# Cross-attention pipeline: the schedule of the score-maximum scan units across trips, with the buffer of partial maxima doubled

A Trainium2 kernel in raw Bass, reviewed for correctness before it was run.

## The reference

~~~python
import numpy as np
import jax
import jax.numpy as jnp
def _softmax(x, axis=-1):
    return jax.nn.softmax(x, axis=axis)
def _gelu(x):
    return jax.nn.gelu(x, approximate=True)
def _silu(x):
    return jax.nn.silu(x)
def _sigmoid(x):
    return jax.nn.sigmoid(x)
def _layernorm(x, axis=-1, eps=1e-05):
    m = jnp.mean(x, axis=axis, keepdims=True)
    v = jnp.var(x, axis=axis, keepdims=True)
    return (x - m) / jnp.sqrt(v + eps)
def _scatter_add(tgt, idx, src, axis=0):
    return tgt.at[idx].add(src)
def _segment_sum(src, seg, n):
    return jax.ops.segment_sum(src, seg, n)
kernel_name = 'mk_xattn_seq_d2_seqx_r8_dc13a5'
def setup_inputs(seed: int=0):
    np.random.seed(seed)
    _w = jnp.asarray
    def _rec_inputs():
        import jax
        import jax.numpy as jnp
        _rk = jax.random.key(seed)
        x = -0.0001951 + 1 * jax.random.normal(jax.random.fold_in(_rk, 1), (32, 56, 128), jnp.float32)
        _lenS = 56 - jax.random.randint(jax.random.fold_in(_rk, 7), (32,), 0, max(1, 56 // 4) + 1, jnp.int32)
        _lenS2 = 1500 - jax.random.randint(jax.random.fold_in(_rk, 8), (32,), 0, max(1, 1500 // 4) + 1, jnp.int32)
        _ctx_1024P = jax.random.normal(jax.random.fold_in(_rk, 11), (32, 16, 128), jnp.float32)
        _ctx_1024c = jax.random.dirichlet(jax.random.fold_in(_rk, 511), 0.3 * jnp.ones((16,), jnp.float32), (32, 1500))
        _ctx_1024t = jnp.einsum('bsk,bkd->bsd', _ctx_1024c, _ctx_1024P)
        _ctx_1024t = _ctx_1024t * jax.lax.rsqrt(jnp.mean(jnp.square(_ctx_1024t)) + 1e-12) * 0.953939
        ctx_1024 = -4.82715e-05 + 0.999928 * (_ctx_1024t + 0.3 * jax.random.normal(jax.random.fold_in(_rk, 611), (32, 1500, 128), jnp.float32))
        _validS = jnp.arange(56)[None, :] < _lenS[:, None]
        _validS2 = jnp.arange(1500)[None, :] < _lenS2[:, None]
        _causal = jnp.tril(jnp.ones((56, 56), dtype=bool))
        mask_BxS_bf0 = jnp.logical_not(jnp.ones((32, 56), dtype=bool))
        return (x, ctx_1024, mask_BxS_bf0)
    x, ctx_1024, mask_BxS_bf0 = _rec_inputs()
    def _L0_xattn_setup():
        import jax, jax.numpy as jnp
        import numpy as np
        B, T, J, C, H = (16, 56, 56, 128, 16)
        HD = C // H
        NEG_INF = float('-inf')
        def _layernorm(x, g, b, eps=1e-05):
            mu = jnp.mean(x, axis=-1, keepdims=True)
            var = jnp.var(x, axis=-1, keepdims=True)
            return (x - mu) * jax.lax.rsqrt(var + eps) * g + b
        def _heads(x):
            Bv, S, _ = x.shape
            return x.reshape(Bv, S, H, HD).transpose(0, 2, 1, 3)
        def _merge(x):
            Bv, _, S, _ = x.shape
            return x.transpose(0, 2, 1, 3).reshape(Bv, S, C)
        def _forward(tgt, src, sa_wqkv, sa_wproj, sa_bproj, ed_wkv, ed_wq, ed_wproj, ed_bproj, ff_w1, ff_b1, ff_w2, ff_b2, ln1_g, ln1_b, ln2_g, ln2_b, ln3_g, ln3_b, tgt_padding_mask):
            scale = C ** (-0.5)
            x = _layernorm(tgt, ln1_g, ln1_b)
            qkv = x @ sa_wqkv
            q, k, v = (_heads(t) for t in jnp.split(qkv, 3, axis=-1))
            wei = jnp.einsum('bhtd,bhsd->bhts', q, k) * scale
            causal = jnp.tril(jnp.ones((T, T), bool))
            wei = jnp.where(causal[None, None], wei, NEG_INF)
            wei = jnp.where(tgt_padding_mask[:, None, None, :], NEG_INF, wei)
            wei = jax.nn.softmax(wei, axis=-1)
            sa_out = _merge(jnp.einsum('bhts,bhsd->bhtd', wei, v)) @ sa_wproj + sa_bproj
            result = tgt + sa_out
            xq = _layernorm(result, ln2_g, ln2_b)
            xs = _layernorm(src, ln2_g, ln2_b)
            kv = xs @ ed_wkv
            k2, v2 = (_heads(t) for t in jnp.split(kv, 2, axis=-1))
            q2 = _heads(xq @ ed_wq)
            wei2 = jnp.einsum('bhtd,bhjd->bhtj', q2, k2) * scale
            wei2 = jax.nn.softmax(wei2, axis=-1)
            ed_out = _merge(jnp.einsum('bhtj,bhjd->bhtd', wei2, v2)) @ ed_wproj + ed_bproj
            result = result + ed_out
            h = jax.nn.relu(_layernorm(tgt, ln3_g, ln3_b) @ ff_w1 + ff_b1)
            result = result + (h @ ff_w2 + ff_b2)
            return result
        key = jax.random.key(seed)
        ks = jax.random.split(key, 16)
        s = 0.02
        return {'tgt': jax.random.normal(ks[0], (B, T, C), jnp.float32), 'src': jax.random.normal(ks[1], (B, J, C), jnp.float32), 'sa_wqkv': jax.random.normal(ks[2], (C, 3 * C), jnp.float32) * s, 'sa_wproj': jax.random.normal(ks[3], (C, C), jnp.float32) * s, 'sa_bproj': jnp.zeros((C,), jnp.float32), 'ed_wkv': jax.random.normal(ks[4], (C, 2 * C), jnp.float32) * s, 'ed_wq': jax.random.normal(ks[5], (C, C), jnp.float32) * s, 'ed_wproj': jax.random.normal(ks[6], (C, C), jnp.float32) * s, 'ed_bproj': jnp.zeros((C,), jnp.float32), 'ff_w1': jax.random.normal(ks[7], (C, 4 * C), jnp.float32) * s, 'ff_b1': jnp.zeros((4 * C,), jnp.float32), 'ff_w2': jax.random.normal(ks[8], (4 * C, C), jnp.float32) * s, 'ff_b2': jnp.zeros((C,), jnp.float32), 'ln1_g': jnp.ones((C,), jnp.float32), 'ln1_b': jnp.zeros((C,), jnp.float32), 'ln2_g': jnp.ones((C,), jnp.float32), 'ln2_b': jnp.zeros((C,), jnp.float32), 'ln3_g': jnp.ones((C,), jnp.float32), 'ln3_b': jnp.zeros((C,), jnp.float32), 'tgt_padding_mask': jnp.zeros((B, T), bool)}
    _L0_xattn_all = _L0_xattn_setup()
    _L0_xattn_in = {k: v for k, v in _L0_xattn_all.items() if k in ('sa_wqkv', 'sa_wproj', 'sa_bproj', 'ed_wkv', 'ed_wq', 'ed_wproj', 'ed_bproj', 'ff_w1', 'ff_b1', 'ff_w2', 'ff_b2', 'ln1_g', 'ln1_b', 'ln2_g', 'ln2_b', 'ln3_g', 'ln3_b')}
    del _L0_xattn_all
    def _L1_xattn_setup():
        import jax, jax.numpy as jnp
        import numpy as np
        B, N, DIM = (2, 256, 128)
        HEADS, DH = (16, 64)
        SEG = 64
        NPM = 16
        NM = 16
        DFF = int(DIM * 4 * 2 / 3)
        EPS = 1.1920929e-07
        def rms_norm(x, w):
            return x * jax.lax.rsqrt(jnp.mean(x * x, axis=-1, keepdims=True) + EPS) * w
        key = jax.random.key(seed)
        ks = jax.random.split(key, 10)
        p = lambda i, shape: jax.random.normal(ks[i], shape, jnp.float32) * 0.02
        return {'x': jax.random.normal(ks[0], (B, N, DIM), jnp.float32), 'mem_out': jax.random.normal(ks[1], (B, N, DIM), jnp.float32), 'attn_norm_w': jnp.ones((DIM,), jnp.float32), 'to_qkv_w': p(2, (DIM, 3 * HEADS * DH)), 'to_out_w': p(3, (HEADS * DH, DIM)), 'persist_mem': jax.random.normal(ks[4], (HEADS, NPM, DH), jnp.float32), 'mem_pool_norm_w': jnp.ones((DIM,), jnp.float32), 'to_mem_tokens_w': p(5, (DIM, DIM)), 'ff_norm_w': jnp.ones((DIM,), jnp.float32), 'ff_w1': p(6, (DIM, 2 * DFF)), 'ff_b1': jnp.zeros((2 * DFF,), jnp.float32), 'ff_w2': p(7, (DFF, DIM)), 'ff_b2': jnp.zeros((DIM,), jnp.float32)}
    _L1_xattn_all = _L1_xattn_setup()
    _L1_xattn_in = {k: v for k, v in _L1_xattn_all.items() if k in ('attn_norm_w', 'to_qkv_w', 'to_out_w', 'persist_mem', 'mem_pool_norm_w', 'to_mem_tokens_w', 'ff_norm_w', 'ff_w1', 'ff_b1', 'ff_w2', 'ff_b2')}
    del _L1_xattn_all
    return {'x': x, 'ctx_1024': ctx_1024, 'mask_BxS_bf0': mask_BxS_bf0, 'L0_xattn_sa_wqkv': _L0_xattn_in['sa_wqkv'], 'L0_xattn_sa_wproj': _L0_xattn_in['sa_wproj'], 'L0_xattn_sa_bproj': _L0_xattn_in['sa_bproj'], 'L0_xattn_ed_wkv': _L0_xattn_in['ed_wkv'], 'L0_xattn_ed_wq': _L0_xattn_in['ed_wq'], 'L0_xattn_ed_wproj': _L0_xattn_in['ed_wproj'], 'L0_xattn_ed_bproj': _L0_xattn_in['ed_bproj'], 'L0_xattn_ff_w1': _L0_xattn_in['ff_w1'], 'L0_xattn_ff_b1': _L0_xattn_in['ff_b1'], 'L0_xattn_ff_w2': _L0_xattn_in['ff_w2'], 'L0_xattn_ff_b2': _L0_xattn_in['ff_b2'], 'L0_xattn_ln1_g': _L0_xattn_in['ln1_g'], 'L0_xattn_ln1_b': _L0_xattn_in['ln1_b'], 'L0_xattn_ln2_g': _L0_xattn_in['ln2_g'], 'L0_xattn_ln2_b': _L0_xattn_in['ln2_b'], 'L0_xattn_ln3_g': _L0_xattn_in['ln3_g'], 'L0_xattn_ln3_b': _L0_xattn_in['ln3_b'], 'L1_xattn_attn_norm_w': _L1_xattn_in['attn_norm_w'], 'L1_xattn_to_qkv_w': _L1_xattn_in['to_qkv_w'], 'L1_xattn_to_out_w': _L1_xattn_in['to_out_w'], 'L1_xattn_persist_mem': _L1_xattn_in['persist_mem'], 'L1_xattn_mem_pool_norm_w': _L1_xattn_in['mem_pool_norm_w'], 'L1_xattn_to_mem_tokens_w': _L1_xattn_in['to_mem_tokens_w'], 'L1_xattn_ff_norm_w': _L1_xattn_in['ff_norm_w'], 'L1_xattn_ff_w1': _L1_xattn_in['ff_w1'], 'L1_xattn_ff_b1': _L1_xattn_in['ff_b1'], 'L1_xattn_ff_w2': _L1_xattn_in['ff_w2'], 'L1_xattn_ff_b2': _L1_xattn_in['ff_b2']}
def reference(x, ctx_1024, mask_BxS_bf0, L0_xattn_sa_wqkv, L0_xattn_sa_wproj, L0_xattn_sa_bproj, L0_xattn_ed_wkv, L0_xattn_ed_wq, L0_xattn_ed_wproj, L0_xattn_ed_bproj, L0_xattn_ff_w1, L0_xattn_ff_b1, L0_xattn_ff_w2, L0_xattn_ff_b2, L0_xattn_ln1_g, L0_xattn_ln1_b, L0_xattn_ln2_g, L0_xattn_ln2_b, L0_xattn_ln3_g, L0_xattn_ln3_b, L1_xattn_attn_norm_w, L1_xattn_to_qkv_w, L1_xattn_to_out_w, L1_xattn_persist_mem, L1_xattn_mem_pool_norm_w, L1_xattn_to_mem_tokens_w, L1_xattn_ff_norm_w, L1_xattn_ff_w1, L1_xattn_ff_b1, L1_xattn_ff_w2, L1_xattn_ff_b2):
    import jax
    import jax.numpy as jnp
    def _L0_xattn_ref(tgt, src, sa_wqkv, sa_wproj, sa_bproj, ed_wkv, ed_wq, ed_wproj, ed_bproj, ff_w1, ff_b1, ff_w2, ff_b2, ln1_g, ln1_b, ln2_g, ln2_b, ln3_g, ln3_b, tgt_padding_mask):
        import jax, jax.numpy as jnp
        import numpy as np
        B, T, J, C, H = (16, 56, 56, 128, 16)
        HD = C // H
        NEG_INF = float('-inf')
        def _layernorm(x, g, b, eps=1e-05):
            mu = jnp.mean(x, axis=-1, keepdims=True)
            var = jnp.var(x, axis=-1, keepdims=True)
            return (x - mu) * jax.lax.rsqrt(var + eps) * g + b
        def _heads(x):
            Bv, S, _ = x.shape
            return x.reshape(Bv, S, H, HD).transpose(0, 2, 1, 3)
        def _merge(x):
            Bv, _, S, _ = x.shape
            return x.transpose(0, 2, 1, 3).reshape(Bv, S, C)
        def _forward(tgt, src, sa_wqkv, sa_wproj, sa_bproj, ed_wkv, ed_wq, ed_wproj, ed_bproj, ff_w1, ff_b1, ff_w2, ff_b2, ln1_g, ln1_b, ln2_g, ln2_b, ln3_g, ln3_b, tgt_padding_mask):
            scale = C ** (-0.5)
            x = _layernorm(tgt, ln1_g, ln1_b)
            qkv = x @ sa_wqkv
            q, k, v = (_heads(t) for t in jnp.split(qkv, 3, axis=-1))
            wei = jnp.einsum('bhtd,bhsd->bhts', q, k) * scale
            causal = jnp.tril(jnp.ones((T, T), bool))
            wei = jnp.where(causal[None, None], wei, NEG_INF)
            wei = jnp.where(tgt_padding_mask[:, None, None, :], NEG_INF, wei)
            wei = jax.nn.softmax(wei, axis=-1)
            sa_out = _merge(jnp.einsum('bhts,bhsd->bhtd', wei, v)) @ sa_wproj + sa_bproj
            result = tgt + sa_out
            xq = _layernorm(result, ln2_g, ln2_b)
            xs = _layernorm(src, ln2_g, ln2_b)
            kv = xs @ ed_wkv
            k2, v2 = (_heads(t) for t in jnp.split(kv, 2, axis=-1))
            q2 = _heads(xq @ ed_wq)
            wei2 = jnp.einsum('bhtd,bhjd->bhtj', q2, k2) * scale
            wei2 = jax.nn.softmax(wei2, axis=-1)
            ed_out = _merge(jnp.einsum('bhtj,bhjd->bhtd', wei2, v2)) @ ed_wproj + ed_bproj
            result = result + ed_out
            h = jax.nn.relu(_layernorm(tgt, ln3_g, ln3_b) @ ff_w1 + ff_b1)
            result = result + (h @ ff_w2 + ff_b2)
            return result
        return _forward(tgt, src, sa_wqkv, sa_wproj, sa_bproj, ed_wkv, ed_wq, ed_wproj, ed_bproj, ff_w1, ff_b1, ff_w2, ff_b2, ln1_g, ln1_b, ln2_g, ln2_b, ln3_g, ln3_b, tgt_padding_mask)
    def _L1_xattn_ref(x, mem_out, attn_norm_w, to_qkv_w, to_out_w, persist_mem, mem_pool_norm_w, to_mem_tokens_w, ff_norm_w, ff_w1, ff_b1, ff_w2, ff_b2):
        import jax, jax.numpy as jnp
        import numpy as np
        B, N, DIM = (2, 256, 128)
        HEADS, DH = (16, 64)
        SEG = 64
        NPM = 16
        NM = 16
        DFF = int(DIM * 4 * 2 / 3)
        EPS = 1.1920929e-07
        def rms_norm(x, w):
            return x * jax.lax.rsqrt(jnp.mean(x * x, axis=-1, keepdims=True) + EPS) * w
        b, n, _ = x.shape
        split_heads = lambda t: t.reshape(b, -1, HEADS, DH).transpose(0, 2, 1, 3)
        pooled = rms_norm(mem_out.mean(axis=1), mem_pool_norm_w)
        mem_tok = jnp.broadcast_to((pooled @ to_mem_tokens_w)[:, None, :], (b, NM, DIM))
        _, k_c, v_c = jnp.split(mem_tok @ to_qkv_w, 3, axis=-1)
        k_extra, v_extra = (split_heads(k_c), split_heads(v_c))
        xn = rms_norm(x, attn_norm_w)
        q, k, v = jnp.split(xn @ to_qkv_w, 3, axis=-1)
        q, k, v = (split_heads(q), split_heads(k), split_heads(v))
        pos = jnp.arange(n)
        inv = 1.0 / 10000.0 ** (jnp.arange(0, DH, 2, dtype=jnp.float32) / DH)
        ang = jnp.repeat(pos[:, None].astype(jnp.float32) * inv[None, :], 2, axis=-1)
        cos, sin = (jnp.cos(ang), jnp.sin(ang))
        def rope(t):
            z = t.reshape(t.shape[:-1] + (-1, 2))
            rh = jnp.stack([-z[..., 1], z[..., 0]], axis=-1).reshape(t.shape)
            return t * cos + rh * sin
        q, k = (rope(q), rope(k))
        pm = jnp.broadcast_to(persist_mem[None], (b, HEADS, NPM, DH))
        kf = jnp.concatenate([k_extra, pm, k], axis=2)
        vf = jnp.concatenate([v_extra, pm, v], axis=2)
        P = NPM + NM
        ki = jnp.arange(kf.shape[2])[None, :]
        qi = pos[:, None]
        causal = qi >= ki - P
        seg = qi // SEG == (ki - P) // SEG
        mask = causal & seg | (ki < P)
        scores = jnp.einsum('bhid,bhjd->bhij', q, kf) * DH ** (-0.5)
        scores = jnp.where(mask[None, None], scores, -1e+30)
        probs = jax.nn.softmax(scores, axis=-1)
        o = jnp.einsum('bhij,bhjd->bhid', probs, vf)
        attn_out = o.transpose(0, 2, 1, 3).reshape(b, n, HEADS * DH) @ to_out_w
        x = x + attn_out
        h = rms_norm(x, ff_norm_w) @ ff_w1 + ff_b1
        a, g = jnp.split(h, 2, axis=-1)
        x = x + jax.nn.silu(g) * a @ ff_w2 + ff_b2
        return x
    x = _L0_xattn_ref(x, ctx_1024, L0_xattn_sa_wqkv, L0_xattn_sa_wproj, L0_xattn_sa_bproj, L0_xattn_ed_wkv, L0_xattn_ed_wq, L0_xattn_ed_wproj, L0_xattn_ed_bproj, L0_xattn_ff_w1, L0_xattn_ff_b1, L0_xattn_ff_w2, L0_xattn_ff_b2, L0_xattn_ln1_g, L0_xattn_ln1_b, L0_xattn_ln2_g, L0_xattn_ln2_b, L0_xattn_ln3_g, L0_xattn_ln3_b, mask_BxS_bf0)
    x = _L1_xattn_ref(x, ctx_1024, L1_xattn_attn_norm_w, L1_xattn_to_qkv_w, L1_xattn_to_out_w, L1_xattn_persist_mem, L1_xattn_mem_pool_norm_w, L1_xattn_to_mem_tokens_w, L1_xattn_ff_norm_w, L1_xattn_ff_w1, L1_xattn_ff_b1, L1_xattn_ff_w2, L1_xattn_ff_b2)
    return x
_drawn_inputs = setup_inputs
def setup_inputs(seed=0):
    import zlib
    import numpy as np
    out = dict(_drawn_inputs(seed))
    spreads = {'L0_xattn_sa_bproj': (0.0, 0.1),
     'L0_xattn_ed_bproj': (0.0, 0.1),
     'L0_xattn_ff_b1': (0.0, 0.1),
     'L0_xattn_ff_b2': (0.0, 0.1),
     'L0_xattn_ln1_g': (1.0, 0.6),
     'L0_xattn_ln1_b': (0.0, 0.8),
     'L0_xattn_ln2_g': (1.0, 0.6),
     'L0_xattn_ln2_b': (0.0, 0.8),
     'L0_xattn_ln3_g': (1.0, 0.6),
     'L0_xattn_ln3_b': (0.0, 0.8),
     'L1_xattn_attn_norm_w': (1.0, 0.6),
     'L1_xattn_mem_pool_norm_w': (1.0, 0.6),
     'L1_xattn_ff_norm_w': (1.0, 0.6),
     'L1_xattn_ff_b1': (0.0, 0.8),
     'L1_xattn_ff_b2': (0.0, 0.1)}
    factors = {'L0_xattn_sa_wqkv': 3.559,
     'L0_xattn_sa_wproj': 3.525,
     'L0_xattn_ed_wq': 200.0,
     'L1_xattn_to_mem_tokens_w': 5.988,
     'L1_xattn_ff_w1': 4.641,
     'L1_xattn_ff_w2': 4.566}
    for name, (base, spread) in spreads.items():
        noise = np.random.default_rng([zlib.crc32(name.encode()), seed]).standard_normal(out[name].shape)
        drawn = base * np.exp(spread * noise) if base else spread * noise
        out[name] = jnp.asarray(drawn.astype(out[name].dtype))
    for name, factor in factors.items():
        out[name] = (out[name] * factor).astype(out[name].dtype)
    return out
~~~

## The kernel before

This version passed the check below.

Parts that the change does not touch are left out, as marked.

~~~python
from contextlib import ExitStack
import numpy as np
import concourse.bass as bass
from concourse import mybir
F32 = mybir.dt.float32
F16 = mybir.dt.float16
BF16 = mybir.dt.bfloat16
I32 = mybir.dt.int32
ALU = mybir.AluOpType
ACT = mybir.ActivationFunctionType
AX = mybir.AxisListType
B, T, C = 32, 56, 128
J = 1500
H0, D0 = 16, 8
H1, D1 = 16, 64
NPAIR = B // 2
TP = 64
KT, KP = 12, 125
KEY = 128
JP = KT * KEY
FF0 = 512
U = 4
DFF, DFFP = 341, 384
PREFIX, NM = 32, 16
# ... lines 25 to 47 left out
CONST_WIDTH = 128 + 16 + 2 + 2 + 64 + NK1 + 64 + 64 + 1
def program(nc, dram):
    ctx = ExitStack()
    with ctx:
        def sb(name, shape, dt=F32):
            return ctx.enter_context(nc.sbuf_tensor(name + "_sb", shape, dt))
        def sem(name):
            return ctx.enter_context(nc.semaphore(name))
        ps_a = ctx.enter_context(nc.psum_tensor("ps_a", [128, 1024], F32))
        ps_b = ctx.enter_context(nc.psum_tensor("ps_b", [128, 1024], F32))
        ps_c = ctx.enter_context(nc.psum_tensor("ps_c", [128, 1024], F32))
        ps_d = ctx.enter_context(nc.psum_tensor("ps_d", [128, 1024], F32))
# ... lines 60 to 75 left out
        NJ = H1 // 2
# ... lines 77 to 88 left out
        def sbe(name, shape, dt=F32):
            return early.enter_context(nc.sbuf_tensor(name + "_sb", shape, dt))
# ... lines 91 to 100 left out
        def sbm(name, shape, dt=F32):
            return self_only.enter_context(nc.sbuf_tensor(name + "_sb", shape, dt))
# ... lines 103 to 141 left out
        per = dict(context_in=16, sums_ready=1, pool_done=1, pooled=1, st_ready=1, stats_ready=1, z_ready=3, t_done=3, xs_ready=3,
                   k_done=3, khigh_ready=3, klow_ready=3, keys_in=144, v_done=3, values_ready=3,
                   scan_done=12, best_ready=12, neg_ready=1, neg_t_done=1,
                   shift_ready=1, shift_in=32, scores_done=12, probs_ready=12, pv_done=12, o_read=1,
                   o_t_done=1, o_rows_ready=1, o_rows_t_done=1, on_ready=1)
        Q = {n: context_in if n == "context_in" else [sem(f"cross_{n}{r}") for r in range(3)] if n.endswith("_in") else sem("cross_" + n) for n in per}
        ln_chain, sum_chain, cleared = sem("ln_chain"), sem("sum_chain"), sem("cleared")
        NLN = 9
# ... lines 150 to 180 left out
        with self_only, ExitStack() as p1:
            def sb1(name, shape, dt=F32):
                return p1.enter_context(nc.sbuf_tensor(name + "_sb", shape, dt))
# ... lines 184 to 206 left out
            NIT = NPAIR // U
# ... lines 208 to 211 left out
            S = {n: sem("self_" + n) for n in names}
            A = {n: sem("rows_" + n) for n in ("z_ready", "zt_done", "xn3_ready", "xn1_ready", "r1_ready", "z2_ready", "z2t_done",
                                               "xq_ready", "q2_done", "q_high", "q_high_out", "q_low_out")}
            dve1, ln_rows = sem("dve1"), sem("ln_rows")
            NL = U + 2 + 2 + 1
# ... lines 217 to 220 left out
            with nc.Block() as block:
# ... lines 222 to 430 left out
                def _(ve):
                    link, _ = chain(ve, ln_rows, 0, 0)
                    def layernorm(out, x, done):
                        for n in range(NPAIR):
                            ins = nc.vector.bn_stats(stats[:, n, :], x[:, n, :])
                        link(ins)
                        for n in range(NPAIR):
                            ins = nc.vector.bn_aggr(meanvar[:, n, :], stats[:, n, :])
                        link(ins)
                        rsqrt(ve, link, rstd[:], meanvar[:, :, 1], newton[:], EPS0)
                        for n in range(NPAIR):
                            ins = nc.vector.tensor_scalar(out[:, n, :], x[:, n, :], meanvar[:, n, 0:1], rstd[:, n:n + 1],
                                                          ALU.subtract, ALU.mult)
                            if n % U == U - 1:
                                ins.then_inc(A[done], 1)
                    ve.wait_ge(x_loaded, 48)
                    layernorm(z, x_all, "z_ready")
                    ve.wait_ge(loaded, n_loads)
                    for q in range(NIT):
                        ve.wait_ge(A["xn3_ready"], q + 1)
                        nc.vector.tensor_scalar(xn[:, q, 0, :], banks[q], cols[:, 0:1], cols[:, 1:2], ALU.mult,
                                                ALU.add).then_inc(A["xn1_ready"], 1)
                    link(nc.vector.tensor_tensor(b_rest[:], rows0[:, 1, :], rows0[:, 2, :], ALU.add))
                    link(nc.vector.tensor_copy(mask0[:], pad_word))
                    link(nc.vector.tensor_scalar(mask0[:], mask0[:], -1e30, None, ALU.mult))
                    link(nc.vector.tensor_tensor(mask0[:], mask0[:],
                                                 causal0.unsqueeze(1).broadcast_to([128, NPAIR, TP]), ALU.add))
                    ve.sem_inc(S["down_read"], 1)
                    with ve.Fori(0, NIT) as i:
                        wait = waiter1(ve, i)
                        link, ends = chain(ve, dve1, i * NL, NL)
                        x4 = x_all[:].rearrange("p (i u) c -> p i u c", u=U)[:, i, :, :]
                        r4 = r1[:].rearrange("p (i u) c -> p i u c", u=U)[:, i, :, :]
                        wait("k0_ready")
                        for u in (0, 1):
                            for b2 in range(2):
                                ins = nc.vector.tensor_tensor(
                                    k_wide[u][:, b2, :, :],
                                    k0[:, 128 * u + 64 * b2:128 * u + 64 * b2 + 64].unsqueeze(1).broadcast_to([128, H0, TP]),
                                    own_head.unsqueeze(2).broadcast_to([128, H0, TP]), ALU.mult)
                            ins.then_inc(S["k_ready"], 1)
                        wait("v_done")
                        nc.vector.tensor_tensor(v_wide[:].rearrange("p n c h d -> p (n c) h d"),
                                                ps_d[:, :].rearrange("p (n h d) -> p n h d", h=2, d=D0),
                                                own_half.unsqueeze(1).unsqueeze(3).broadcast_to([128, 16 * U, 2, D0]),
                                                ALU.mult).then_inc(S["v_ready"], 1)
                        for u in range(U):
                            wait("s0_done", u + 1)
                            link(nc.vector.tensor_tensor(s0[u][:], (ps_a, ps_c)[u % 2][:, :].rearrange("p (h s) -> p h s", h=H0),
                                                         mask0[:].rearrange("p (i u) s -> p i u s", u=U)[:, i, u, :].unsqueeze(1).broadcast_to([128, H0, TP]), ALU.add))
                            nc.vector.reduce_max(s_max[:, u, :], s0[u][:], AX.X).then_inc(S["s0_max"], 1)
                        for u in range(U):
                            wait("e0_ready", u + 1)
                            ins = nc.vector.reduce_sum(s_sum[:, u, :], s0[u][:], AX.X)
                        link(ins)
                        link(nc.vector.reciprocal(s_sum[:], s_sum[:]))
                        link(nc.vector.tensor_tensor(r4, x4, rows0[:, 0, :].unsqueeze(1).broadcast_to([128, U, C]), ALU.add))
                        link(nc.vector.tensor_tensor(x4, r4, b_rest[:].unsqueeze(1).broadcast_to([128, U, C]), ALU.add))
                        wait("down_done")
                        nc.vector.tensor_tensor(x4, banks[6].rearrange("p (u c) -> p u c", u=U), x4, ALU.add
                                                ).then_inc(S["down_read"], 1)
                        wait("o0_done")
                        nc.vector.tensor_tensor(o0[:].rearrange("p (n d) -> p n d", d=D0),
                                                banks[0].rearrange("p (n d) -> p n d", d=D0),
                                                s_sum[:].rearrange("p u h -> p (u h)").unsqueeze(2).broadcast_to([128, U * H0, D0]),
                                                ALU.mult).then_inc(S["o0_ready"], 1)
                        wait("sa_done")
                        ve.wait_ge(S["down_read"], i + 2)
                        nc.vector.tensor_tensor(r4, banks[3].rearrange("p (u c) -> p u c", u=U), r4, ALU.add)
                        link(nc.vector.tensor_tensor(x4, banks[3].rearrange("p (u c) -> p u c", u=U), x4, ALU.add))
                        ends()
                    ve.sem_inc(A["r1_ready"], 1)
                    link, _ = chain(ve, ln_rows, 17, 0)
                    layernorm(z, r1, "z2_ready")
                    ve.wait_ge(context_in[0], 16)
                    for k in range(KT):
                        ins = nc.vector.bn_stats(st[:, k, :], context[0][:, k, :])
                    ins.then_inc(Q["st_ready"], 1)
                    for q in range(NIT):
                        ve.wait_ge(A["q_high"], q + 1)
                        link(nc.vector.scalar_tensor_tensor(q_halves[:, q, 1, :], banks[4 + q], float(C) ** -0.5, q_halves[:, q, 0, :],
                                                            ALU.mult, ALU.subtract))
                        nc.vector.tensor_tensor(q_split[:, 2 * U * q:2 * U * q + 2 * U, 1, :].rearrange("p b (h t) -> p b h t", h=2),
                                                q_halves[:, q, 1, :].rearrange("p (b t) -> p b t", t=TP)[:, :, 0:T].unsqueeze(2).broadcast_to([128, 2 * U, 2, T]),
                                                own_in_pair.unsqueeze(1).unsqueeze(3).broadcast_to([128, 2 * U, 2, T]),
                                                ALU.mult).then_inc(A["q_low_out"], 1)
        with ExitStack() as p2:
            def sb2(name, shape, dt=F32):
                return p2.enter_context(nc.sbuf_tensor(name + "_sb", shape, dt))
            GROUPS, GN = 4, 2 * T
            UNITS = {**{q: q + 2 for q in range(9)}, 10: 0, 11: 1, 9: 11}
            AHEAD = (10, 11)
            COMBINE, NEG, SHIFT = 9, 9, 10
            KEYS, VALUES = (1, 2, 3), (4, 5, 6)
            TURN = (9, 10, 11)
            STATS, SUM = (4, 5, 6, 7), 11
            O_TURN, O_BACK = 0, 7
            PARTS = 4
            W = H0 * T
            NQ = 4
            keys = [sb2(f"keys{r}", [128, GROUPS, JP], F16) for r in range(3)]
            queries = [sb2(f"queries{r}", [128, GROUPS, NQ, GN], F16) for r in range(2)]
            values = [sb2(f"values{r}", [KEY, KT, 8, 32]) for r in range(3)]
            xs_t = sb2("xs_t", [128, JP])
            k_split = sb2("k_split", [128, 2, J], F16)
            tops = sb2("tops", [2 * T, 2, GROUPS, 3])
            probs = [sb2(f"probs{r}", [KEY, W]) for r in range(2)]
            neg_max = sb2("neg_max", [2 * T, 8])
            shift = sb2("shift", [8, 2, 2 * T], F16)
            o_wide = sb2("o_wide", [128, 4 * T])
            o_rec = sb2("o_rec", [T, 16])
            o_rows = sb2("o_rows", [T, C])
            keys_filled = sem("keys_filled")
            o_chain = sem("o_chain")
            m_chain = sem("m_chain")
            ring = [ps_c[:, 0:512], ps_c[:, 512:1024]]
            o_bank = ps_d[:, 0:4 * T]
            misc = ps_d[:, 512:1024]
            def halves(ps):
                return ps.rearrange("p (e n) -> p e n", e=2)[:, :, 0:448]
            def steps(emit):
                for b in range(-5, B + 1):
                    emit(b, b % 3, lambda d, b=b: 0 <= b + d < B)
            def landed(n, d, r):
                return Q[n][(r + d) % 3]
            def waiter(eng, b, r):
                def wait(n, d, k):
                    if n.endswith("_in"):
                        if k == 0:
                            d, k = d - 1, per[n]
                        if b + d >= 0:
                            eng.wait_ge(landed(n, d, r), (b + d) // 3 * per[n] + k)
                    elif (b + d) * per[n] + k > 0:
                        eng.wait_ge(Q[n], (b + d) * per[n] + k)
                return wait
            def queries_of(b, e, g):
                return queries[b // NQ % 2][64 * e:64 * e + 64, g, b % NQ, :]
            with nc.Block() as block:
                @block.gpsimd
                def _(pool):
                    def clear():
                        n = 2
                        for r in range(3):
                            for where, value in ((values[r][:, :, :, 17:32], 0.0), (values[r][:, 0:KT - 1, :, 16:17], 1.0)):
                                pool.wait_ge(cleared, n)
                                nc.gpsimd.memset(where, value).then_inc(cleared, 1)
                                n += 1
                            pool.wait_ge(cleared, n)
                            nc.gpsimd.tensor_copy(values[r][:, KT - 1, :, 16:17], valid.unsqueeze(1).broadcast_to([KEY, 8, 1])
                                                  ).then_inc(cleared, 1)
                            n += 1
                            pool.wait_ge(cleared, n)
                            nc.gpsimd.memset(keys[r][:, :, J:JP], 0.0).then_inc(cleared, 1)
                            n += 1
                    def emit(b, r, has):
                        wait = waiter(pool, b, r)
                        if has(3) and b + 3 > 0:
                            wait("st_ready", 3, 1)
                            wait("z_ready", 2, 3)
                            context_deviation(pool, b + 3)
                            wait("stats_ready", 3, 1)
                            wait("sums_ready", 3, 1)
                            alone(pool)
                            context_normed(r)
                        if has(4) and b + 4 > 0:
                            wait("context_in", 4, 16)
                            wait("pool_done", 4, 0)
                            alone(pool)
                            context_sums(pool, b + 4, (r + 1) % 3)
                        if b == -5:
                            nc.gpsimd.memset(xs_t[:, J:JP], 0.0).then_inc(cleared, 1)
                        if b == -4:
                            clear()
                    steps(emit)
                @block.sync
                def _(sp):
                    for r in range(3):
                        sp.dma_start(keys[r][3:128:PARTS, :, 0:J], dram["ones"]).then_inc(keys_filled, 16)
                    def load_queries(n):
                        for part, half in ((0, 0), (1, 1), (2, 0)):
                            sp.dma_start(queries[n % 2][part:128:PARTS, :, :, :],
                                         q_split[:, NQ * n:NQ * n + NQ, half, :]).then_inc(queries_in[n % 2], 16)
                        sp.dma_start(queries[n % 2][3:128:PARTS, :, :, :], dram["zeros"]).then_inc(queries_in[n % 2], 16)
                    def emit(b, r, has):
                        wait = waiter(sp, b, r)
                        r2 = (r + 2) % 3
                        if has(5) and b + 5 >= 3:
                            wait("t_done", 2, 3)
                            load_context(sp, b + 5, (r + 5) % 3)
                        wait("scores_done", 0, 0)
                        if b % NQ == 0 and has(NQ):
                            load_queries(b // NQ + 1)
                        if has(2):
                            for u in range(3):
                                for part, half in ((0, 0), (1, 0), (2, 1)):
                                    wait("klow_ready" if half else "khigh_ready", 2, u + 1)
# ... lines 627 to 635 left out
                def _(pe):
# ... lines 637 to 648 left out
                    def scores(b, r, k):
                        for g in range(GROUPS):
                            for e in range(2):
                                last = nc.tensor.matmul(ps_a[:, 512 * e + GN * g:512 * e + GN * g + GN],
# ... lines 653 to 655 left out
                    def emit(b, r, has):
                        wait = waiter(pe, b, r)
                        r2 = (r + 2) % 3
                        def scan(n, d):
                            if n == 0:
                                wait("keys_in", d, 144)
                                pe.wait_ge(queries_in[(b + d) // NQ % 2], ((b + d) // NQ // 2 + 1) * 64)
                                if b + d == 0:
                                    pe.wait_ge(keys_filled, 48)
                            wait("best_ready", d, n)
                            g, u = n // 3, n % 3
                            for e in range(2):
# ... lines 668 to 671 left out
                        for s in range(KT):
                            d = 2 if s in AHEAD else 1
                            if has(2) and s in KEYS:
                                u = KEYS.index(s)
# ... lines 676 to 681 left out
                            if has(d):
                                scan(UNITS[s], d)
                            if s > 0 and has(0):
                                wait("probs_ready", 0, s)
# ... lines 686 to 710 left out
                                if u < 2:
                                    wait("values_ready", 2, u + 2)
                                else:
                                    wait("xs_ready", 3, 1)
                                for k in range(4):
                                    last = nc.tensor.transpose(ring[u % 2][:, KP * k:KP * k + KP],
                                                               context[r][:, 4 * u + k, :], ident[0:KP, 0:KP])
                                last.then_inc(Q["t_done"], 1)
                            if has(-1) and s == O_TURN:
                                wait("o_read", -1, 1)
                                if has(0):
                                    wait("shift_ready", 0, 1)
                                else:
                                    wait("on_ready", -2, 1)
                                if has(3):
                                    wait("pooled", 3, 1)
                                alone(pe)
                                for e in range(4):
                                    last = nc.tensor.transpose(misc[0:T, 128 * e:128 * e + 128],
                                                               o_wide[:, T * e:T * e + T], ident)
                                last.then_inc(Q["o_t_done"], 1)
                            if has(-1) and s == O_BACK:
                                wait("o_rows_ready", -1, 1)
                                alone(pe)
                                nc.tensor.transpose(misc[:, 0:T], o_rows[:], ident[0:T, 0:T]).then_inc(Q["o_rows_t_done"], 1)
                            if has(1) and s == NEG:
                                wait("neg_ready", 1, 1)
                                if has(-1):
                                    wait("on_ready", -1, 1)
                                else:
                                    wait("pooled", 3, 1)
                                nc.tensor.transpose(misc[0:8, 0:2 * T], neg_max[:], ident[0:2 * T, 0:2 * T]).then_inc(Q["neg_t_done"], 1)
                            if has(4) and s == SUM:
                                wait("sums_ready", 4, 1)
                                wait("pooled", 3, 1)
                                if has(1):
                                    wait("shift_ready", 1, 1)
                                nc.tensor.matmul(misc[:, 0:1], sums[:, 0, :], ones[:], start=True, stop=True
                                                 ).then_inc(Q["pool_done"], 1)
                    steps(emit)
                @block.scalar
                def _(act):
                    def emit(b, r, has):
                        wait = waiter(act, b, r)
                        r2 = (r + 2) % 3
                        for s in range(KT):
                            if has(2) and s in KEYS:
                                u = KEYS.index(s)
                                wait("k_done", 2, u + 1)
                                wait("keys_in", 2, 0)
                                nc.scalar.copy(k_split[:, 0, 500 * u:500 * u + 500], ring[u % 2][:, 0:500]
                                               ).then_inc(Q["khigh_ready"], 1)
                            if s > 0 and has(0):
                                wait("scores_done", 0, s + 1)
                                wait("pv_done", 0, s - 1)
                                nc.scalar.activation(probs[s % 2][:].rearrange("p (e n) -> p e n", e=2),
                                                     halves(ps_a[:, :]), ACT.Exp).then_inc(Q["probs_ready"], 1)
                            if s == 0 and has(-1):
                                wait("pv_done", -1, KT)
                                nc.scalar.copy(o_wide[:], o_bank).then_inc(Q["o_read"], 1)
                            if has(4) and s == SUM:
                                wait("pool_done", 4, 1)
                                nc.scalar.copy(pool_all[:, b + 4:b + 5], misc[:, 0:1]).then_inc(Q["pooled"], 1)
                            if s == 0 and has(0):
                                wait("scores_done", 0, s + 1)
                                wait("pv_done", 0, s - 1)
                                nc.scalar.activation(probs[s % 2][:].rearrange("p (e n) -> p e n", e=2),
                                                     halves(ps_a[:, :]), ACT.Exp).then_inc(Q["probs_ready"], 1)
                            if has(2) and s in VALUES:
                                u = VALUES.index(s)
                                wait("v_done", 2, u + 1)
                                wait("pv_done", -1, KT)
                                nc.scalar.copy(values[r2][:, 4 * u:4 * u + 4, :, 0:16],
                                               ring[1 - u % 2].rearrange("p (k g n) -> p k g n", k=4, g=8)
                                               ).then_inc(Q["values_ready"], 1)
                            if has(3) and s in TURN:
                                u = TURN.index(s)
                                wait("t_done", 3, u + 1)
                                wait("v_done", 2, u + 1)
                                nc.scalar.activation(xs_t[:, 500 * u:500 * u + 500], ring[u % 2][:, 0:500], ACT.Identity,
                                                     bias=cols[:, 3:4], scale=cols[:, 2:3]).then_inc(Q["xs_ready"], 1)
                    steps(emit)
                @block.vector
                def _(ve):
                    def emit(b, r, has):
                        wait = waiter(ve, b, r)
                        o_link, _ = chain(ve, o_chain, b - 1, 1)
                        m_link, _ = chain(ve, m_chain, b + 1, 1)
                        def keep_best(n, d):
                            wait("scan_done", d, n + 1)
                            nc.vector.tensor_reduce(tops[:, :, n // 3, n % 3],
                                                    ps_b[0:2 * T, :].rearrange("p (e n) -> p e n", e=2)[:, :, 0:500],
                                                    axis=AX.X, op=ALU.max, negate=True).then_inc(Q["best_ready"], 1)
                        for s in range(KT):
                            if has(1) and s == SHIFT:
                                wait("neg_t_done", 1, 1)
                                wait("shift_in", 1, 0)
                                m_link(nc.vector.tensor_copy(shift[:, 0, :], misc[0:8, 0:2 * T]))
                                nc.vector.tensor_tensor(shift[:, 1, :], misc[0:8, 0:2 * T], shift[:, 0, :],
                                                        ALU.subtract).then_inc(Q["shift_ready"], 1)
                            d = 2 if s in AHEAD else 1
                            if has(d):
                                keep_best(UNITS[s], d)
                            if has(1) and s == COMBINE:
                                wait("best_ready", 1, 12)
                                nc.vector.tensor_reduce(neg_max[:], tops[:].rearrange("p e g u -> p (e g) u"), axis=AX.X, op=ALU.min).then_inc(Q["neg_ready"], 1)
                            if has(-1) and s == O_TURN:
                                wait("o_t_done", -1, 1)
                                t4 = misc[0:T, :].rearrange("p (e h q r) -> p e h q r", e=2, h=2, q=4)
                                rec = o_rec[:].rearrange("p (e h q) -> p e h q", e=2, h=2)
                                o_link(nc.vector.reciprocal(o_rec[:], misc[0:T, :].rearrange("p (n r) -> p n r", r=32)[:, :, 16]))
                                rows = o_rows[:].rearrange("p (e q h d) -> p e q h d", e=2, q=4, h=2)
                                for h in range(2):
                                    ins = nc.vector.tensor_tensor(rows[:, :, :, h, :], t4[:, :, h, :, 8 * h:8 * h + 8],
                                                                  rec[:, :, h, :].unsqueeze(3).broadcast_to([T, 2, 4, 8]),
                                                                  ALU.mult)
                                ins.then_inc(Q["o_rows_ready"], 1)
                            if has(-1) and s == O_BACK:
                                wait("o_rows_t_done", -1, 1)
                                nc.vector.tensor_copy(on_all[:, b - 1, 0:T], misc[:, 0:T]).then_inc(Q["on_ready"], 1)
                            if has(2) and s in KEYS:
                                u = KEYS.index(s)
                                wait("khigh_ready", 2, u + 1)
                                wait("keys_in", 2, 0)
                                nc.vector.tensor_tensor(k_split[:, 1, 500 * u:500 * u + 500], ring[u % 2][:, 0:500],
                                                        k_split[:, 0, 500 * u:500 * u + 500], ALU.subtract
                                                        ).then_inc(Q["klow_ready"], 1)
                            if has(4) and s in STATS and b + 4 > 0:
                                u = STATS.index(s)
                                if u == 0:
                                    wait("context_in", 4, 16)
                                    wait("stats_ready", 3, 1)
                                for k in range(3 * u, 3 * u + 3):
                                    ins = nc.vector.bn_stats(st[:, k, :], context[(r + 1) % 3][:, k, :])
                                if u == 3:
                                    ins.then_inc(Q["st_ready"], 1)
                    steps(emit)
        early.close()
        with ExitStack() as p3:
            def sb3(name, shape, dt=F32):
                return p3.enter_context(nc.sbuf_tensor(name + "_sb", shape, dt))
            NB = 2 * U
            NIT = NPAIR // U
            NKM = TP + NM
            SC = 4 * NK1
            half_gate_b = sb3("half_gate_b", [128, 3])
            ident16 = sb3("ident16", [128, 128], BF16)
            causal16 = sb3("causal16", [128, 4, NK1], BF16)
            mem_rows = sb3("mem_rows", [B, C])
            mem_cols = sb3("mem_cols", [128, B])
            mem_t = sb3("mem_t", [128, B])
            mem_k = sb3("mem_k", [128, NJ, B])
            st_all = sb3("st_all", [128, NPAIR + 1, 6])
            mv_all = sb3("mv_all", [128, NPAIR + 1, 2])
            ms_all = sb3("ms_all", [128, 3, NPAIR + 1])
            xm = sb3("xm", [128, B, NKM])
            xm_now = sb3("xm_now", [128, NB, NKM])
            st1 = sb3("st1", [128, U, 6])
            mv1 = sb3("mv1", [128, U, 2])
            ms1 = sb3("ms1", [128, 3, U])
            h = sb3("h", [128, U, C])
            normed = sb3("normed", [128, U, C])
            NTURN = 4
            turn_a = [sb3(f"turn_a{n}", [128, NB, TP]) for n in range(NTURN)]
            turn_b = [sb3(f"turn_b{n}", [128, NB, TP]) for n in range(NTURN)]
            q1 = sb3("q1", [128, NJ, U * 128])
            normed_all = q1[:, 0:4, :].rearrange("p q (u c) -> p (q u) c", u=U)
            k1 = sb3("k1", [128, NJ, NB, NK1])
            v1 = sb3("v1", [NK1, NB, 1024])
            s1 = [sb3(f"s1_{u}", [128, 16, NK1]) for u in range(U)]
            s1_max = sb3("s1_max", [128, U, 16])
            s1_sum = sb3("s1_sum", [128, U, 16])
            e1_t = [sb3(f"e1_t{n}", [NK1, 16, 128]) for n in range(2)]
            o1_t = [sb3(f"o1_t{n}", [128, NJ, 128]) for n in range(2)]
            h_t = sb3("h_t", [128, U * 128])
            gate_e = sb3("gate_e", [128, 3, U * 128])
            y = sb3("y", [128, U, C])
            per3 = dict(turn_done=16, turn_read=16, sines=16, rotated=16, v_done=2 * NB, v_ready=2 * NB, s_done=2 * U,
                        s_read=U, s_top=U, s_copied=U, s_shifted=U, e_ready=U, sum_ready=U, e_normal=U, et_done=2 * U,
                        et_ready=2 * U, o_done=2 * U, o_ready=2 * U, up_done=3, gate_tanh=3, up_ready=3,
                        out_done=U)
            names = ["xm_ready", "h_ready", "hn_ready", "ht_done", "ht_ready", "down_done", "y_ready", *per3]
            R = {n: sem("segment_" + n) for n in names}
            stored = sem("stored")
            loaded_v = sem("loaded_v")
            persist_ready = sem("persist_ready")
            tail_chain, main_chain = sem("tail_chain"), sem("main_chain")
            mem_pe, mem_dve = sem("mem_pe"), sem("mem_dve")
            head_pe, head_act, head_dve = sem("head_pe"), sem("head_act"), sem("head_dve")
            NTAIL, NMAIN = 2 + 2 + 11 + 3 * 2 + 1, 1 + U + U
            UP_AT, HT_AT, DOWN_AT = (4, 8, 12), 3, 15
            def waiter3(eng, i):
                def wait(n, k=1, d=0):
                    value = (i + d) * per3.get(n, 1) + k
                    if not isinstance(value, int) or value > 0:
                        eng.wait_ge(R[n], value)
# ... lines 907 to 921 left out
            with nc.Block() as block:
# ... lines 923 to 1178 left out
                def _(ve):
# ... lines 1180 to 1218 left out
                    def emit(i, mlp, attention):
# ... lines 1220 to 1280 left out
                        def total(u):
                            wait("e_ready", u + 1)
                            link(nc.vector.reduce_sum(s1_sum[:, u, :], s1[u][:], AX.X))
                            nc.vector.reciprocal(s1_sum[:, u, :], s1_sum[:, u, :]).then_inc(R["sum_ready"], 1)
                        for u in range(U):
                            wait("s_done", u + 1)
                            link(nc.vector.reduce_max(top1(u, 0), scores1(u), AX.X))
                            nc.vector.tensor_tensor(s1_view(u, 0), scores1(u),
                                                    top1(u, 0).unsqueeze(3).broadcast_to([128, 2, 4, NK1]),
                                                    ALU.subtract).then_inc(R["s_read"], 1)
                        for u in range(U):
                            wait("s_done", U + u + 1)
                            nc.vector.reduce_max(top1(u, 1), scores1(u), AX.X).then_inc(R["s_top"], 1)
                            if u >= 2:
                                total(u - 2)
# ... lines 1296 to 1303 left out
INPUTS = {
# ... lines 1305 to 1351 left out
def kernel(**inputs):
# ... lines 1353 to 1356 left out
    dram = {n: nc.dram_tensor(f"in_{n}", a.shape, mybir.dt.from_np(a.dtype), kind="ExternalInput").ap()
            for n, a in arrays.items()}
    dram["out"] = nc.dram_tensor("out", (B, T, C), F32, kind="ExternalOutput").ap()
# ... lines 1360 to 1363 left out
~~~

## The change

The scan that finds each row's largest score runs twelve units per batch, spread over two trips of the software pipeline. The change moves one more unit into the earlier trip: units 0 to 2 of batch b+2 run in slots 9 to 11 of trip b, and units 3 to 11 follow in slots 0 to 8 of trip b+1. The maxima of a batch are then complete one slot earlier, so the combine step runs at the start of slot 9 and the negated maximum reaches the score matmuls sooner. The partial maxima `tops` get two buffers, chosen by batch parity, so that a new batch's units do not share a buffer with the combine.

~~~diff
--- before.py
+++ after.py
@@ -517,10 +517,10 @@
         with ExitStack() as p2:
             def sb2(name, shape, dt=F32):
                 return p2.enter_context(nc.sbuf_tensor(name + "_sb", shape, dt))
             GROUPS, GN = 4, 2 * T
-            UNITS = {**{q: q + 2 for q in range(9)}, 10: 0, 11: 1, 9: 11}
-            AHEAD = (10, 11)
+            UNITS = {**{q: q + 3 for q in range(9)}, 9: 0, 10: 1, 11: 2}
+            AHEAD = (9, 10, 11)
             COMBINE, NEG, SHIFT = 9, 9, 10
             KEYS, VALUES = (1, 2, 3), (4, 5, 6)
             TURN = (9, 10, 11)
             STATS, SUM = (4, 5, 6, 7), 11
@@ -532,9 +532,9 @@
             queries = [sb2(f"queries{r}", [128, GROUPS, NQ, GN], F16) for r in range(2)]
             values = [sb2(f"values{r}", [KEY, KT, 8, 32]) for r in range(3)]
             xs_t = sb2("xs_t", [128, JP])
             k_split = sb2("k_split", [128, 2, J], F16)
-            tops = sb2("tops", [2 * T, 2, GROUPS, 3])
+            tops = [sb2(f"tops{n}", [2 * T, 2, GROUPS, 3]) for n in range(2)]
             probs = [sb2(f"probs{r}", [KEY, W]) for r in range(2)]
             neg_max = sb2("neg_max", [2 * T, 8])
             shift = sb2("shift", [8, 2, 2 * T], F16)
             o_wide = sb2("o_wide", [128, 4 * T])
@@ -797,9 +797,9 @@
                         o_link, _ = chain(ve, o_chain, b - 1, 1)
                         m_link, _ = chain(ve, m_chain, b + 1, 1)
                         def keep_best(n, d):
                             wait("scan_done", d, n + 1)
-                            nc.vector.tensor_reduce(tops[:, :, n // 3, n % 3],
+                            nc.vector.tensor_reduce(tops[(b + d) % 2][:, :, n // 3, n % 3],
                                                     ps_b[0:2 * T, :].rearrange("p (e n) -> p e n", e=2)[:, :, 0:500],
                                                     axis=AX.X, op=ALU.max, negate=True).then_inc(Q["best_ready"], 1)
                         for s in range(KT):
                             if has(1) and s == SHIFT:
@@ -807,14 +807,14 @@
                                 wait("shift_in", 1, 0)
                                 m_link(nc.vector.tensor_copy(shift[:, 0, :], misc[0:8, 0:2 * T]))
                                 nc.vector.tensor_tensor(shift[:, 1, :], misc[0:8, 0:2 * T], shift[:, 0, :],
                                                         ALU.subtract).then_inc(Q["shift_ready"], 1)
+                            if has(1) and s == COMBINE:
+                                wait("best_ready", 1, 12)
+                                nc.vector.tensor_reduce(neg_max[:], tops[(b + 1) % 2][:].rearrange("p e g u -> p (e g) u"), axis=AX.X, op=ALU.min).then_inc(Q["neg_ready"], 1)
                             d = 2 if s in AHEAD else 1
                             if has(d):
                                 keep_best(UNITS[s], d)
-                            if has(1) and s == COMBINE:
-                                wait("best_ready", 1, 12)
-                                nc.vector.tensor_reduce(neg_max[:], tops[:].rearrange("p e g u -> p (e g) u"), axis=AX.X, op=ALU.min).then_inc(Q["neg_ready"], 1)
                             if has(-1) and s == O_TURN:
                                 wait("o_t_done", -1, 1)
                                 t4 = misc[0:T, :].rearrange("p (e h q r) -> p e h q r", e=2, h=2, q=4)
                                 rec = o_rec[:].rearrange("p (e h q) -> p e h q", e=2, h=2)
~~~

## The check

The check is the build for the chip, then a run in the instruction-level simulator with its race detector on. The run must end, and the outputs must be finite and agree with the reference within bounds. The ways it can end:

A. it passes
B. a data race: two accesses to the same memory (SBUF, PSUM or DRAM) that nothing orders, a PSUM bank conflict among them
C. a semaphore race: a wait that different increments can meet, or an increment or clear that is not ordered with a wait and can change what the wait sees
D. deadlock or hang: instructions wait on each other for ever, whether the build finds the cycle, the simulator stops, or the run times out
E. NaN or inf turns up in an output or on the way
F. wrong values: finite, but they differ from the reference by more than the check allows
G. a read of memory that was never written or still holds another tile's data, or an access out of bounds
H. the build refuses the kernel: no space, an operand or instruction that the hardware rules do not allow, or a check of the builder such as low-precision accumulation
I. the chip stops the program with an error

## The review, before the run

**Unit coverage and counts.** `UNITS` now maps slots 0..8 to units 3..11 and slots 9, 10, 11 to units 0, 1, 2, with `AHEAD = (9, 10, 11)`. For batch n the order is 0, 1, 2 in trip n-2 and 3..11 in trip n-1, so it stays monotonic.
- `scan_done` and `best_ready` each rise by 12 per batch.
- Batch 0 starts in trip -2 at slot 9, where `keep_best` waits for counts 1, 2, 3. Trip -1 continues with 4..12.
- In trip 30 `has(2)` is false, so slots 9..11 emit nothing. Batch 31 finishes at slot 8, and the combine waits for 32*12 = 384, which is the final total.

**`ps_b`.** It is single-buffered. Each scan does `wait("best_ready", d, n)`. Unit 0 of batch b+2 therefore waits for (b+2)*12, meaning that unit 11 of batch b+1 has been read. The read waits for `scan_done` n+1. Both directions are ordered.

**`tops`.** `keep_best` writes `tops[(b + d) % 2]`, and the combine reads `tops[(b + 1) % 2]`.
- With d=1 the parity is that of b+1; with d=2 it is that of b+2. All twelve units of a batch land in one buffer, so no entry is read unwritten.
- The combine waits for `best_ready` at (b+1)*12+12, so the same-engine read after write has a semaphore.
- Batch b+2 reuses the buffer of batch b, which was combined in trip b-1. Between the two, VectorE waits for `neg_t_done` at `SHIFT` in trip b-1. TensorE raises that only after it has waited for `neg_ready`. The reuse is ordered.

**`neg_max`.** The combine of trip b overwrites it. TensorE's previous read is covered by the `neg_t_done` wait at slot 10 of trip b-1.

**Deadlock: the place that deserves the least trust.** VectorE now runs `keep_best(0, 2)` at slot 9, before `SHIFT` at slot 10. It needs TensorE's unit-0 scan, which waits for `keys_in` of batch b+2.
- Those DMAs are on the sync queue in trip b. They need `khigh_ready` and `klow_ready`, which slots 1..3 of the same trip produce.
- The visible sync code issues the key DMAs directly after `wait("scores_done", 0, 0)` and the query load. The issue of the shift DMAs is not shown. If it stood before the key DMAs there would be a cycle: key DMA, shift, `SHIFT`, `keep_best`, scan, key DMA. The `has(2)` key loop comes first and the omitted lines follow it, so the keys do not wait for this trip's shift.
- On TensorE at slot 9 the scan comes before the `NEG` transpose. The combine has been moved ahead of `keep_best`, and it needs only slots up to 8. `NEG` then gets `neg_ready`, and `SHIFT` gets `neg_t_done`. No cycle.
- Sync's `t_done` and `scores_done` waits refer to trip b-1.

**Queries and keys.**
- The `n == 0` branch still holds the `keys_in`, `queries_in` and first `keys_filled` waits, and unit 0 still runs first.
- Query group k is loaded in trip 4k-4 and first scanned in trip 4k-2.
- The shift DMA for batch b+1 can overlap scans of batch b+2, but they use different `b % NQ` columns. That overlap existed before.
- `keys[r2]` is refilled only after batch b-1's scores are done.
- `keys_in` is one semaphore per batch residue mod 3. Its increments and targets are unchanged.

**`misc` bank.** `NEG` still waits for `on_ready` or `pooled`, and `SUM` waits for `shift_ready`. VectorE's read at `SHIFT` stays between them.

**Ring banks.** The k, v and transpose turns keep their slots and waits. VectorE's slot 1..3 reads still follow `khigh_ready`.

**Space.** The second `tops` costs 2*4*3*4 = 96 bytes per partition. The `sb2` tensors total about 102 KB, and the omitted outer and early tensors are unlikely to bring that to the limit. The later `sb3` phase looks larger.

**Numerics.** The same 500-column maxima are combined, so the values do not change.

Chances: A 0.90, B 0.03, C 0.01, D 0.03, E 0.00, F 0.01, G 0.01, H 0.01, I 0.00.

Forecast: A

## The result

The version passed the check. It also gave the right result on a Trainium2 chip.

## An earlier try

An earlier version of this change failed with a data race:

~~~text
RaceCondition: Single-core race (core 0)
WRITE(tops_sb) without proper synchronization with prior op READ(tops_sb) which is DVE instruction #297, but this WRITE is only synchronized with DVE instructions through #296.
Prior Instruction I-15384 : DVE TensorReduce wait:S[cross_best_ready]>=12 out=[dt.float32@neg_max_sb_set:[[8, 112], [1, 8]]] in=[dt.float32@tops_sb_set:[[24, 112], [3, 8], [1, 3]]] op=AluOpType.min axis=AxisListType.X  update:S[cross_neg_ready]++1
Current Instruction I-15386 : DVE TensorReduce wait:S[cross_scan_done]>=13 out=[dt.float32@tops_sb_set:[[24, 112], [12, 2]]] in=[dt.float32@ps_b_set:[[1024, 112], [512, 2], [1, 500]]] op=AluOpType.max axis=AxisListType.X negate=True  update:S[cross_best_ready]++1
~~~

From that version to this one:

~~~diff
--- before.py
+++ after.py
@@ -527,19 +527,19 @@
             O_TURN, O_BACK = 0, 7
             PARTS = 4
             W = H0 * T
             NQ = 4
             keys = [sb2(f"keys{r}", [128, GROUPS, JP], F16) for r in range(3)]
             queries = [sb2(f"queries{r}", [128, GROUPS, NQ, GN], F16) for r in range(2)]
             values = [sb2(f"values{r}", [KEY, KT, 8, 32]) for r in range(3)]
             xs_t = sb2("xs_t", [128, JP])
             k_split = sb2("k_split", [128, 2, J], F16)
-            tops = sb2("tops", [2 * T, 2, GROUPS, 3])
+            tops = [sb2(f"tops{n}", [2 * T, 2, GROUPS, 3]) for n in range(2)]
             probs = [sb2(f"probs{r}", [KEY, W]) for r in range(2)]
             neg_max = sb2("neg_max", [2 * T, 8])
             shift = sb2("shift", [8, 2, 2 * T], F16)
             o_wide = sb2("o_wide", [128, 4 * T])
             o_rec = sb2("o_rec", [T, 16])
             o_rows = sb2("o_rows", [T, C])
             keys_filled = sem("keys_filled")
             o_chain = sem("o_chain")
             m_chain = sem("m_chain")
@@ -792,31 +792,31 @@
                     steps(emit)
                 @block.vector
                 def _(ve):
                     def emit(b, r, has):
                         wait = waiter(ve, b, r)
                         o_link, _ = chain(ve, o_chain, b - 1, 1)
                         m_link, _ = chain(ve, m_chain, b + 1, 1)
                         def keep_best(n, d):
                             wait("scan_done", d, n + 1)
-                            nc.vector.tensor_reduce(tops[:, :, n // 3, n % 3],
+                            nc.vector.tensor_reduce(tops[(b + d) % 2][:, :, n // 3, n % 3],
                                                     ps_b[0:2 * T, :].rearrange("p (e n) -> p e n", e=2)[:, :, 0:500],
                                                     axis=AX.X, op=ALU.max, negate=True).then_inc(Q["best_ready"], 1)
                         for s in range(KT):
                             if has(1) and s == SHIFT:
                                 wait("neg_t_done", 1, 1)
                                 wait("shift_in", 1, 0)
                                 m_link(nc.vector.tensor_copy(shift[:, 0, :], misc[0:8, 0:2 * T]))
                                 nc.vector.tensor_tensor(shift[:, 1, :], misc[0:8, 0:2 * T], shift[:, 0, :],
                                                         ALU.subtract).then_inc(Q["shift_ready"], 1)
                             if has(1) and s == COMBINE:
                                 wait("best_ready", 1, 12)
-                                nc.vector.tensor_reduce(neg_max[:], tops[:].rearrange("p e g u -> p (e g) u"), axis=AX.X, op=ALU.min).then_inc(Q["neg_ready"], 1)
+                                nc.vector.tensor_reduce(neg_max[:], tops[(b + 1) % 2][:].rearrange("p e g u -> p (e g) u"), axis=AX.X, op=ALU.min).then_inc(Q["neg_ready"], 1)
                             d = 2 if s in AHEAD else 1
                             if has(d):
                                 keep_best(UNITS[s], d)
                             if has(-1) and s == O_TURN:
                                 wait("o_t_done", -1, 1)
                                 t4 = misc[0:T, :].rearrange("p (e h q r) -> p e h q r", e=2, h=2, q=4)
                                 rec = o_rec[:].rearrange("p (e h q) -> p e h q", e=2, h=2)
                                 o_link(nc.vector.reciprocal(o_rec[:], misc[0:T, :].rearrange("p (n r) -> p n r", r=32)[:, :, 16]))
                                 rows = o_rows[:].rearrange("p (e q h d) -> p e q h d", e=2, q=4, h=2)
~~~

## Which parts matter

Each of these was run through the same check:

- the change without its part at lines 521 to 522 (from `UNITS = {**{q: q + 2 for q in range(9)}, 10: 0, 11: 1, 9: 11}`) of the kernel before: deadlocked ("DeadlockException: Deadlock detected! / simulate(): machine quiescent with 13 timeline(s) still parked — deadlock: /   core 0 I-1078: parked on SemWait { wait: SyncWait { sync_type: semaphore, id: 109, ant_name: Some("cross_pool_done"), wait_mode: sem_ge_imm, wait_value: Some(4), wait_reg: None }, receive_overhead_ns: 8 }")
- the change without its part at lines 811 to 811 (from `d = 2 if s in AHEAD else 1`) of the kernel before: deadlocked ("DeadlockException: Deadlock detected! / simulate(): machine quiescent with 11 timeline(s) still parked — deadlock: /   core 0 I-1078: parked on SemWait { wait: SyncWait { sync_type: semaphore, id: 109, ant_name: Some("cross_pool_done"), wait_mode: sem_ge_imm, wait_value: Some(4), wait_reg: None }, receive_overhead_ns: 8 }")

## Why

**The partial maxima.** This is the place an earlier try decides. With one `tops`, the combine of batch 0 (`wait:S[cross_best_ready]>=12`) and the next write (`wait:S[cross_scan_done]>=13`) raced. The count 13 is 1*12+0+1, unit 0 of batch 1, which trip -1 emits at slot 9 just after the combine. The detector reported the write synchronised only through DVE instruction #296, while the read was #297. VectorE program order alone did not count.

The kernel before had one buffer and passed. There unit 0 ran at slot 10, below the `SHIFT` block, whose `wait("neg_t_done", 1, 1)` implies that the combine has ended: TensorE raises `neg_t_done` only after `wait("neg_ready", 1, 1)`. Moving unit 0 to slot 9 put it above that wait.

Two buffers restore the order. `tops[(b + d) % 2]` sends batch b+2 to the buffer that batch b+1's combine does not read. The next writer of the combine's buffer comes one trip later, at slot 9, after the `SHIFT` wait at slot 10 of the combine's own trip. Writer and reader agree on parity because both index by batch number: b+d in `keep_best`, b+1 in the combine.

**Place of the combine against the table.** Batch 0 gets units 0, 1, 2 in trip -2 and units 3 to 11 in slots 0 to 8 of trip -1. `best_ready` is therefore due to reach 12 before the slot 9 combine waits for 12.

With the old table and the moved combine, only 2+9 = 11 units come before it. In VectorE's order the combine stands first and `keep_best(11, 1)` directly after it, in the same slot. The combine waits for an increment that only that later instruction can give, and the run without lines 521 to 522 deadlocked.

The run without the part at line 811 also deadlocked. The plain reading is that the insertion was dropped while the deletion below it stayed, so nothing raises `neg_ready`. In TensorE's order the `NEG` transpose at slot 9 stands before the `SUM` matmul at slot 11, and it waits for ever.

Both messages show a wait for `cross_pool_done` at 4. The fourth increment is the `SUM` matmul of trip -1 (batches 0 to 3 in trips -4 to -1), behind that `NEG`. The printed wait is a consequence, not the origin.

**The scan now ahead of `SHIFT`.** In VectorE, `keep_best(0, 2)` at slot 9 stands before `SHIFT` at slot 10. It needs TensorE's scan, which waits for `keys_in` of batch b+2. Those keys come from `khigh_ready` and `klow_ready` in slots 1 to 3. Had the sync queue issued this trip's shift loads ahead of the key loads, the chain would close into a cycle (not run). The shift loads are in left-out lines, which begin inside the key loop, so the head of that loop stands ahead of them; the pass shows that no cycle forms. On TensorE the slot 9 scan precedes `NEG` and does not need it.

**`ps_b` and `neg_max`.** The scan's `wait("best_ready", d, n)` and the reduction's `wait("scan_done", d, n + 1)` still alternate because the unit numbers stay in order. The combine's overwrite of `neg_max` follows the previous trip's `neg_t_done` wait.

**Not settled.** No run shows a speed gain. The combine left below `keep_best`, with two buffers, was not run. No run separates the needed moves from merely convenient ones beyond the two left-out parts and the single buffer.

## On a chip

A simulator pass leaves open whether the real overlap of VectorE instructions matches the model; one right result on a Trainium2 chip shows right values for that run, not for every timing. The Trainium skill's page "VectorE: DVE Perf Modes" says that the pipeline flush between VectorE instructions does not make a same-engine read after write safe. The single-buffer hazard was a write after a read, and nothing shown says what a chip would have done with it.

## The review in hindsight

The review forecast A and was right. The deciding step was its `tops` entry: it followed parity for d=1 and d=2, then found the wait between reuse and the last read: "VectorE waits for `neg_t_done` at `SHIFT` in trip b-1". That is the order the earlier single-buffer try lacked. It also checked that the moved combine "needs only slots up to 8", the condition whose failure deadlocked the run with the old table.

One gap is real though harmless: it did not say why the second buffer is needed. Comparing the old slot 10, below `SHIFT`, with the new slot 9, above it, would have shown that a wait which used to cover the overwrite no longer stood between. Its claim that the shift loads follow the key loads was an inference from where the left-out lines stand, and it marked that area as the least trusted; the pass is consistent with it.

## What to carry to other kernels

When a unit of work moves to an earlier slot, list the waits it used to stand behind on its own engine. One that looks unrelated may have been what ordered a buffer's reuse, and the detector does not accept VectorE program order in its place. When a wait for a full count moves up, count the increments that stand before it in the same engine's code: where that engine alone gives them, 11 of 12 is a deadlock. In a deadlock report, trace the printed wait back to its missing increment, since it may sit far from the origin.
